# A change to a kernel

A Trainium2 kernel in raw Bass. Each change is traced through the code before it is run; then its result is given, and at the end why.

## The inputs

From the reference program:

~~~python
kernel_name = 'mk_sandwich_d2_jaxref_r8_1ccd9b'
~~~

The reference program's inputs, by name, type and shape:

~~~text
L0_attn_x: float32 [1, 1024, 256]
L0_attn_Wq: float32 [256, 256]
L0_attn_bq: float32 [256]
L0_attn_Bq: float32 [16, 256]
L0_attn_Aq: float32 [256, 16]
L0_attn_Wk: float32 [256, 256]
L0_attn_bk: float32 [256]
L0_attn_Bk: float32 [16, 256]
L0_attn_Ak: float32 [256, 16]
L0_attn_Wv: float32 [256, 256]
L0_attn_bv: float32 [256]
L0_attn_Bv: float32 [16, 256]
L0_attn_Av: float32 [256, 16]
L0_attn_Wo: float32 [256, 256]
L0_attn_bo: float32 [256]
L0_attn_Bo: float32 [16, 256]
L0_attn_Ao: float32 [256, 16]
L0_ffn_Wg: float32 [2, 256, 8]
L0_ffn_bg: float32 [2, 8]
L0_ffn_Wup: float32 [6, 256, 128]
L0_ffn_bup: float32 [6, 128]
L0_ffn_Wsw: float32 [6, 128, 128]
L0_ffn_bsw: float32 [6, 128]
L0_ffn_Wdn: float32 [6, 128, 256]
L0_ffn_bdn: float32 [6, 256]
L0_ffn_Wsu: float32 [256, 256]
L0_ffn_bsu: float32 [256]
L0_ffn_Wsa: float32 [128, 128]
L0_ffn_bsa: float32 [128]
L0_ffn_Wsd: float32 [256, 256]
L0_ffn_bsd: float32 [256]
L1_attn_Wq: float32 [256, 256]
L1_attn_Wk: float32 [256, 64]
L1_attn_Wv: float32 [256, 64]
L1_attn_Wo: float32 [256, 256]
L1_ffn_router_w: float32 [8, 256]
L1_ffn_gate_w: float32 [8, 512, 256]
L1_ffn_up_w: float32 [8, 512, 256]
L1_ffn_down_w: float32 [8, 256, 512]
~~~

## The kernel

This version passes the check below. Parts that the changes do not touch are left out, as marked.

~~~python
from contextlib import ExitStack
import numpy as np
import concourse.bass as bass
from concourse import mybir
F32 = mybir.dt.float32
F32R = mybir.dt.float32r
BF16 = mybir.dt.bfloat16
ALU = mybir.AluOpType
ACT = mybir.ActivationFunctionType
AX = mybir.AxisListType
P = 128
T = 1024
NT = T // P
HALF = 512
D = 256
NC = D // P
HEADS, HD = 16, 16
GROUPS, GH = 4, 4
PARTS = 3
# ... lines 20 to 29 left out
ROUNDS = 2
# ... lines 31 to 41 left out
def build(nc, a, out, ctx):
    K = 1024
# ... lines 44 to 48 left out
    A_, C_, D_, E_, F_, G_, H_, I_, J_ = (0, 24 * K, 56 * K, 80 * K, 96 * K, 105 * K, 129 * K, 177 * K, 189 * K)
    x_res = sb("x_res", [P, NT, D], F32, A_)
# ... lines 51 to 54 left out
    parts = [sb(f"parts{i}", [P, PARTS, T], BF16, D_ + 6 * K * i) for i in range(4)]
    qf = sb("qf", [P, 2, HALF], F32, E_)
    qd = sb("qd", [P, 2, HALF], F32, E_ + 4 * K)
# ... lines 58 to 66 left out
    lora = sb("lora", [16, 2, 4, D], F32, H_ + 16 * K)
# ... lines 68 to 73 left out
    ident = small("ident", [P, P], F32)
# ... lines 75 to 77 left out
    mask_raw = small("mask_raw", [P, 2, P], F32)
    mask_b = small("mask_b", [P, 2, P], BF16)
    tri = small("tri", [P, 8, 8], F32)
    bqk = small("bqk", [P, 2, NC], F32)
    bv_b = small("bv_b", [P, D], F32)
    bo_b = small("bo_b", [96, D], F32)
# ... lines 84 to 86 left out
    mv = small("mv", [P, NT, 2], F32)
    rstd = small("rstd", [P, NT], F32)
# ... lines 89 to 95 left out
    sel = small("sel", [96, 8, P], F32R)
    bst = small("bst", [96, D], F32R)
    bst_raw = small("bst_raw", [96, D], F32)
    b_up = small("b_up", [P, N0], F32)
    b_sw = small("b_sw", [P, N0], F32)
    b_sd = small("b_sd", [P, NC], F32)
    bg_b = small("bg_b", [P, ROUNDS, 8], F32)
    sel_raw = sb("sel_raw", [96, 8, P], F32, H_ + 28 * K)
# ... lines 104 to 150 left out
    PS = ctx.enter_context(nc.psum_tensor("PS", [P, 8, HALF], F32))
    sems = {}
    def sem(name):
        assert name not in sems, name
        sems[name] = ctx.enter_context(nc.semaphore(name))
        return sems[name]
    class Stage:
        @staticmethod
        def sync(sp):
            pass
        @staticmethod
        def gpsimd(pool):
            pass
        @staticmethod
        def scalar(act):
            pass
        @staticmethod
# ... lines 168 to 208 stand in the diff
    stages.append(Start)
    POWER_STEPS = 4
# ... lines 211 to 221 stand in the diff
            dve.wait_ge(self.stat, self.stat0 + 8 * hf + 4)
            for t in range(4 * hf, 4 * hf + 4):
                dve.bn_aggr(mv[:, t, :], stats[:, t, :]).then_inc(self.stat, 1)
        def power(self, pool, hf):
            ts = slice(4 * hf, 4 * hf + 4)
            steps = self.pool0 + POWER_STEPS * hf
            pool.wait_ge(self.stat, self.stat0 + 8 * hf + 8)
            pool.wait_ge(s_cst_b, 1)
            pool.tensor_scalar(rstd[:, ts], mv[:, ts, 1], EPS, None, ALU.add).then_inc(self.step, 1)
            pool.wait_ge(self.step, steps + 1)
            pool.tensor_tensor(rstd[:, ts], rstd[:, ts], mhalf[:, ts], ALU.pow).then_inc(self.step, 1)
            pool.tensor_scalar(nmean[:, ts], mv[:, ts, 0], -1.0, None, ALU.mult).then_inc(self.step, 1)
            pool.wait_ge(self.step, steps + 3)
            pool.tensor_tensor(nmean[:, ts], nmean[:, ts], rstd[:, ts], ALU.mult).then_inc(self.step, 1)
        def apply(self, act, hf, src, dst):
            act.wait_ge(self.step, self.pool0 + POWER_STEPS * (hf + 1))
# ... lines 238 to 246 stand in the diff
        s_lo = sem(tag + "_lo") if transposed else None
        s_keep = sem(tag + "_kept") if keep else None
        class Norms(Stage):
            x, hi, lo, kept = s_new, s_hi, s_lo, s_keep
            @staticmethod
            def vector(dve):
                if src:
                    for hf in range(2):
                        wait_src(dve, hf)
                        post.moments(dve, hf, src)
                for hf in range(2):
                    if src:
                        for t in range(4 * hf, 4 * hf + 4):
                            dve.wait_ge(post.y, post.y0 + t + 1)
                            dve.tensor_tensor(x_res[:, t, :], x_res[:, t, :], work[:, t, :], ALU.add).then_inc(s_new, 1)
                        dve.wait_ge(s_new, 4 * hf + 4)
                    else:
# ... lines 264 to 277 stand in the diff
            @staticmethod
            def gpsimd(pool):
                for n in (post, pre):
                    if n:
                        for hf in range(2):
                            n.power(pool, hf)
# ... lines 284 to 292 stand in the diff
                                                 work[:, 4 * hf + i, P * c:P * c + P], ident[:])
                            m.then_inc(s_t, 1)
            @staticmethod
            def scalar(act):
                if src:
# ... lines 298 to 319 stand in the diff
    def w0(m, lo):
        if m == 3:
            return wo_lo if lo else wo_hi
# ... lines 323 to 342 stand in the diff
                   .then_inc(s_wlo, 1)
        @staticmethod
        def scalar(act):
# ... lines 346 to 352 stand in the diff
            pool.wait_ge(s_cst_b, 1)
            pool.wait_ge(Norm.step, 2 * POWER_STEPS)
            pool.memset(vaug[:], 1.0).then_inc(s_cst_b, 1)
            pool.wait_ge(s_cst_b, 2)
# ... lines 357 to 362 stand in the diff
            pool.wait_ge(s_cst_b, 5)
            pool.tensor_copy(mask_b[:], mask_raw[:]).then_inc(s_cst_b, 1)
            pool.wait_ge(s_cst_b, 6)
            pool.tensor_copy(sel[:], sel_raw[:]).then_inc(s_cst_b, 1)
            pool.wait_ge(s_cst_b, 7)
            pool.tensor_copy(bo_st[:], bo_b[:]).then_inc(s_cst_b, 1)
            pool.wait_ge(s_cst_b, 8)
# ... lines 370 to 375 stand in the diff
        k = 0
        for c in range(chunks):
            for w, x in ((w_hi, x_hi), (w_lo, x_hi), (w_hi, x_lo)):
# ... lines 379 to 381 left out
    def split_parts(tag, units):
        s_f = sem(tag + "_f32")
        s_p1, s_d, s_p2, s_p3 = (sem(tag + x) for x in ("_part1", "_rest", "_part2", "_part3"))
        class Split:
            f, p1, d, p2, p3 = s_f, s_p1, s_d, s_p2, s_p3
            @staticmethod
            def free(eng, n):
                if n >= 2:
                    eng.wait_ge(s_p1, n - 1)
                    eng.wait_ge(s_d, n - 1)
            @staticmethod
            def act_first(act, n):
                dst, hf = units[n]
                act.wait_ge(s_f, n + 1)
                act.activation(dst[:, 0, HALF * hf:HALF * hf + HALF], qf[:, n % 2, :], ACT.Copy).then_inc(s_p1, 1)
            @staticmethod
            def act_second(act, n):
                dst, hf = units[n]
# ... lines 400 to 411 stand in the diff
            def dve_second(dve, n):
                dst, hf = units[n]
                dve.wait_ge(s_p2, n + 1)
                dve.wait_ge(s_d, n + 1)
                dve.tensor_tensor(dst[:, 2, HALF * hf:HALF * hf + HALF], qd[:, n % 2, :],
                                  dst[:, 1, HALF * hf:HALF * hf + HALF], ALU.subtract).then_inc(s_p3, 1)
        return Split
    units0 = [(op, m, hf) for m in range(2) for op in range(2) for hf in range(2)]
    split0 = split_parts("qk0", [(parts[2 * m + op], hf) for op, m, hf in units0])
    s_qk0 = sem("qk0_product")
# ... lines 422 to 427 stand in the diff
            pe.wait_ge(s_wlo, 3)
# ... lines 429 to 435 stand in the diff
                        lambda c: xhi[:, c, h], lambda c: xlo[:, c, h], NC).then_inc(s_qk0, 1)
            for n in range(NT):
                t = slice(P * n, P * n + P)
                if n >= 4:
                    pe.wait_ge(s_vaug0, n - 3)
                product(pe, PS[:, (6, 7, 2, 3)[n % 4], 0:D], lambda c: xhi[:, c, t], lambda c: xlo[:, c, t],
                        lambda c: wqkv_hi[:, 2, c, :], lambda c: wqkv_lo[:, 2, c, :], NC).then_inc(s_v0, 1)
        @staticmethod
        def scalar(act):
# ... lines 445 to 461 stand in the diff
            dve.wait_ge(s_cst_b, CONSTS)
            for n in range(NT):
                dve.wait_ge(s_v0, n + 1)
                dve.tensor_tensor(vaug[:, n, 0:HEADS * VW].rearrange("p (h w) -> p h w", w=VW)[:, :, 0:HD],
                                  PS[:, (6, 7, 2, 3)[n % 4], 0:D].rearrange("p (h w) -> p h w", w=HD),
# ... lines 467 to 479 stand in the diff
            tstart.append(len(steps))
            for kt in range(4 * (qh + 1) if causal else NT):
                steps.append((u, kt, max(0, P * kt - HALF * qh) if causal else 0))
        tstart.append(len(steps))
        NS = len(steps)
        tiles, send = [], []
        for u, (g, qh) in enumerate(units):
            for hl in range(GH):
                for qt in range(4):
                    keys = P * (4 * qh + qt + 1) if causal else T
                    for kh in range(-(-keys // HALF)):
                        tiles.append((u, hl, qt, kh, min(HALF, keys - HALF * kh)))
            send.append(len(tiles))
# ... lines 493 to 512 left out
        def operands(eng, g):
            eng.wait_ge(s_ld[g % 2], (g // 2 + 1) * (per_q + (0 if k_once else per_k)) + (per_k if k_once else 0)
                        if (not k_once or g % 2 == 0) else (g // 2 + 1) * per_q)
            if k_once and g % 2 == 1:
                eng.wait_ge(s_ld[0], per_q + per_k)
        def load(sp, g):
# ... lines 519 to 524 left out
            if not k_once or g == 0:
                for i in range(SLOTS):
                    sp.dma_start(ka[g % 2][HD * i:HD * i + HD, :, :],
                                 scr_k[m, K_SLOT[i], off:off + 64, :].rearrange("(h d) t -> d h t", h=GH))\
# ... lines 529 to 533 left out
        class Att(Stage):
# ... lines 535 to 537 left out
            @staticmethod
            def sync(sp):
                def scratch(m):
# ... lines 541 to 546 stand in the diff
                    sp.wait_ge(s_nmE, v + 1)
                    for p in range(PARTS):
                        sp.dma_start(qa[g % 2][KS + p:KS + p + 1, qh, :, :].rearrange("p h c -> p (h c)")
                                     .rearrange("p (r c) -> p r c", c=P),
                                     nmt[16 * p:16 * p + 16, v % 2, :]).then_inc(s_nmR[v % 2], 16)
                    if qh == 0 and 1 <= g <= 2:
                        scratch(1)
                        sp.wait_ge(s_T, 2 * tstart[2 * g])
                        load(sp, g + 1)
            @staticmethod
            def gpsimd(pool):
                for v in range(len(units)):
# ... lines 559 to 565 left out
                    pool.tensor_tensor(nmf[:, b, :], nmd[:, b, :], nmp[:, b, 0, :], ALU.subtract).then_inc(s_nm, 1)
# ... lines 567 to 569 left out
                    pool.tensor_tensor(nmp[:, b, 2, :], nmf[:, b, :], nmp[:, b, 1, :], ALU.subtract).then_inc(s_nm, 1)
# ... lines 571 to 573 left out
            def tensor(pe):
# ... lines 575 to 617 left out
                pe.wait_ge(s_cst_b, CONSTS)
# ... lines 619 to 721 left out
    def out_projection(tag, att, wo_ready, bias):
        s_t = sem(tag + "_transposed")
        s_hi = sem(tag + "_hi")
        s_lo = sem(tag + "_lo")
        s_o = sem(tag + "_product")
        class Out(Stage):
            ready = s_o
            @staticmethod
            def tensor(pe):
                for hf in range(2):
                    pe.wait_ge(att.attn_ready, 7 + hf)
                    for c in range(NC):
                        for i in range(4):
                            m = pe.transpose(PS[:, 2 * hf + c, P * i:P * i + P],
                                             attn[:, 4 * hf + i, P * c:P * c + P], ident[:])
                        m.then_inc(s_t, 1)
                wo_ready(pe)
                for n in range(NT):
                    t = slice(P * n, P * n + P)
                    pe.wait_ge(s_lo, 2 * (n // 4) + 2)
                    m = product(pe, bank_tile(n), lambda c: xhi[:, c, t], lambda c: xlo[:, c, t],
                                lambda c: wo_hi[:, c, :], lambda c: wo_lo[:, c, :], NC, stop=bias is None)
                    if bias is not None:
                        m = pe.matmul(bank_tile(n), sel[:, 0, :], bias[:], start=False, stop=True)
                    m.then_inc(s_o, 1)
# ... lines 747 to 753 left out
            def vector(dve):
                for k in range(4):
                    hf, c = divmod(k, 2)
                    dve.wait_ge(s_hi, k + 1)
                    dve.tensor_tensor(xlo[:, c, HALF * hf:HALF * hf + HALF], PS[:, k, :],
                                      xhi[:, c, HALF * hf:HALF * hf + HALF].bitcast(F32), ALU.subtract).then_inc(s_lo, 1)
# ... lines 760 to 779 left out
    def split_f0(pool, v):
# ... lines 781 to 783 left out
        for n in range(2 * (v - 1), min(2 * v, len(f0_chunks))):
# ... lines 785 to 790 left out
            pool.wait_ge(s_wf, 2 * n + 1)
            pool.tensor_tensor(lo, raw, hi.bitcast(F32), ALU.subtract).then_inc(s_wf, 1)
            pool.wait_ge(s_wf, 2 * n + 2)
# ... lines 794 to 800 stand in the diff
    work0 = sb("work0", [P, NT, D], F32, 70 * K)
    post0 = pre_f0 = norms("to_f0", work0, bank_tile, lambda dve, hf: dve.wait_ge(out0.ready, 4 * hf + 4), keep=res_t)
    stages.append(post0)
    last_x = post0.x
    def before(dve, step, logit, gt, eq, n):
        lj = logit[:].unsqueeze(2).broadcast_to([P, n, 8, 8])
        li = logit[:].unsqueeze(3).broadcast_to([P, n, 8, 8])
        dve.tensor_tensor(gt[:], lj, li, ALU.is_gt).then_inc(step.sem, 1)
        dve.tensor_tensor(eq[:], lj, li, ALU.is_equal).then_inc(step.sem, 1)
        step.wait(dve, 2)
        dve.tensor_tensor(eq[:], eq[:], tri[:].unsqueeze(1).broadcast_to([P, n, 8, 8]), ALU.mult).then_inc(step.sem, 1)
        step.wait(dve, 1)
        dve.tensor_tensor(gt[:], gt[:], eq[:], ALU.add).then_inc(step.sem, 1)
        step.wait(dve, 1)
    class Steps:
        def __init__(self, s, at=0):
            self.sem, self.at = s, at
        def wait(self, eng, k):
            self.at += k
            eng.wait_ge(self.sem, self.at)
    def stack_weights(dve, step, w, st):
        dve.tensor_copy(st[:, :, 0:8], w[:]).then_inc(step.sem, 1)
        step.wait(dve, 1)
        dve.tensor_tensor(st[:, :, 32:40], w[:], st[:, :, 0:8].bitcast(F32), ALU.subtract).then_inc(step.sem, 1)
        dve.tensor_copy(st[:, :, 64:72], st[:, :, 0:8].bitcast(F32)).then_inc(step.sem, 1)
        step.wait(dve, 2)
    NQ = 2 * ROUNDS
# ... lines 828 to 853 left out
    def gate_slot(q):
        return max(0, N0 * q - 1)
# ... lines 856 to 863 left out
    def sum_slot(k):
        q, r = divmod(k - ULAG - N0 + 1, N0)
        return q if r == 0 and 0 <= q < NQ else None
    class Ffn0(Stage):
        @staticmethod
        def sync(sp):
            sp.dma_start(wg_sb[:], a["w_g0"]).then_inc(s_wgl, 16)
        @staticmethod
        def tensor(pe):
            def gate(q):
# ... lines 874 to 880 stand in the diff
                    pe.wait_ge(s_wbe, E0 * q)
                for i in range(4):
                    for c in range(NC):
                        m = pe.matmul(PS[:, 7, 8 * i:8 * i + 8], (xc_t if r else res_t)[:, c, HALF * hf + P * i:HALF * hf + P * i + P],
                                      wg_sb[:, r, c, :], start=c == 0, stop=c == NC - 1)
                m.then_inc(s_gm, 1)
            def rows(q):
                pe.wait_ge(s_gs, GSTEPS * (q + 1))
                for i in range(4):
                    m = pe.transpose(PS[0:96, 7, P * i:P * i + P], wst[:, i, :].bitcast(F32), ident[:])
                m.then_inc(s_gT, 1)
            def spread(q, e):
# ... lines 893 to 896 left out
                pe.matmul(PS[:, 7, :], sel[:, e, :], wt0[:, q % 2, :], start=True, stop=True).then_inc(s_wbm, 1)
            def up(k):
                q, n = divmod(k, N0)
                hf = q % 2
                if n == 0:
                    if q < 2:
                        pe.wait_ge(pre_f0.lo, 2 * hf + 2)
                    else:
                        pe.wait_ge(s_xl, 2 * (q - 1))
                if k >= 4:
                    pe.wait_ge(s_g, k - 3)
                h = slice(HALF * hf, HALF * hf + HALF)
                product(pe, PS[:, k % 4, :], lambda c: w_up_hi[:, n, c, :], lambda c: w_up_lo[:, n, c, :],
                        lambda c: xhi[:, c, h], lambda c: xlo[:, c, h], NC).then_inc(s_up, 1)
            def inner(k):
                n = k % N0
                pe.wait_ge(s_hlo, k + 1)
# ... lines 914 to 917 left out
            def down(k):
# ... lines 919 to 922 left out
                for m in range(NC):
                    mm = product(pe, PS[:, 5 + m, :], lambda c: w_dn_hi[:, n, P * m:P * m + P],
                                 lambda c: w_dn_lo[:, n, P * m:P * m + P], lambda c: g_hi[:, k % 3, :],
                                 lambda c: g_lo[:, k % 3, :], 1, start=n == 0, stop=False)
                    if n == N0 - 1:
                        mm = pe.matmul(PS[:, 5 + m, :], bst[:, P * m:P * m + P], wt0[:, q % 2, :], start=False, stop=True)
                mm.then_inc(s_dn, 1)
# ... lines 930 to 937 stand in the diff
                        if k == spread_slot(q, e):
# ... lines 939 to 944 stand in the diff
                    for e in range(0, E0, 2):
                        if k == spread_slot(q, e):
# ... lines 947 to 950 left out
        def scalar(act):
            def keep_spread(k, first):
                for q in range(NQ):
# ... lines 954 to 996 left out
        def vector(dve):
            dve.memset(wst[:].bitcast(F32), 0.0).then_inc(s_f0c, 1)
            dve.tensor_copy(bst[:], bst_raw[:]).then_inc(s_f0c, 1)
# ... lines 1000 to 1003 left out
            def gate(q, part):
# ... lines 1005 to 1008 left out
                if part == 0:
# ... lines 1010 to 1012 left out
                    dve.tensor_tensor(gl[:], PS[:, 7, 0:32].rearrange("p (t e) -> p t e", e=8),
                                      bg_b[:, r, :].unsqueeze(1).broadcast_to([P, 4, 8]), ALU.add).then_inc(s_gs, 1)
# ... lines 1015 to 1138 left out
    def attn1_load(pool):
        pool.wait_ge(s_wf, F0_SPLIT)
        pool.dma_start(stage[:, 0:at], a["w_a1"]).then_inc(s_a1_ld, 16)
        pool.wait_ge(post0.x, NT)
        pool.dma_start(rope[:], a["rope"]).then_inc(s_rope, 16)
    def attn1_hi(dve, n):
        c, w, hi, lo = a1_chunks[n]
        if n == 0:
            dve.wait_ge(s_a1_ld, 16)
            dve.wait_ge(post0.x, NT)
        dve.tensor_copy(hi, stage[:, c:c + w]).then_inc(s_a1h, 1)
    def attn1_lo(pool, n):
        c, w, hi, lo = a1_chunks[n]
        pool.wait_ge(s_a1h, n + 1)
        pool.tensor_tensor(lo, stage[:, c:c + w], hi.bitcast(F32), ALU.subtract).then_inc(s_a1, 1)
# ... lines 1154 to 1158 left out
            def tensor(pe):
                for t in range(NT):
                    if t % 4 == 0:
                        wait_src(pe, t // 4)
                    for c in range(NC):
                        m = pe.transpose(bank_tile(t)[:, P * c:P * c + P],
                                         src_t[:, c, P * t:P * t + P], ident[:])
                    m.then_inc(s_t, 1)
        return Back
    if UPTO >= 2:
        stages.append(Ffn0)
        back0 = tokens_again("f0", xc_t, lambda pe, hf: pe.wait_ge(s_acc, 2 * NQ))
        stages.append(back0)
        work_f0 = sb("work_f0", [P, NT, D], F32, 70 * K)
        post_f0 = pre1 = norms("to_attn1", work_f0, bank_tile, lambda dve, hf: dve.wait_ge(back0.ready, 4 * hf + 4))
        stages.append(post_f0)
# ... lines 1175 to 1177 left out
    split1 = split_parts("qk1", [(parts[part_of[op, m]], hf) for op, m, hf in units1])
    s_qk1 = sem("qk1_product")
    s_cos, s_sin = sem("qk1_cos"), sem("qk1_sin")
    s_v1 = sem("v1_product")
# ... lines 1182 to 1187 stand in the diff
            pe.wait_ge(s_a1, len(a1_chunks))
            for n, (op, m, hf) in enumerate(units1):
                pe.wait_ge(pre1.lo, 2 * hf + 2)
                if n >= 2:
                    pe.wait_ge(s_sin, n - 1)
                h = slice(HALF * hf, HALF * hf + HALF)
                for r in range(2):
                    if op == "q":
                        hi, lo = (lambda c: w1q_hi[:, r, c, P * m:P * m + P]), (lambda c: w1q_lo[:, r, c, P * m:P * m + P])
                    else:
                        hi, lo = (lambda c: w1k_hi[:, r, c, :]), (lambda c: w1k_lo[:, r, c, :])
                    mm = product(pe, PS[:, 4 + 2 * (n % 2) + r, :], hi, lo, lambda c: xhi[:, c, h], lambda c: xlo[:, c, h], NC)
                mm.then_inc(s_qk1, 1)
            for n in range(NT):
                t = slice(P * n, P * n + P)
                mm = product(pe, PS[:, 2, 64 * n:64 * n + 64], lambda c: xhi[:, c, t], lambda c: xlo[:, c, t],
                             lambda c: w1v_hi[:, c, :], lambda c: w1v_lo[:, c, :], NC)
            mm.then_inc(s_v1, 1)
# ... lines 1206 to 1213 left out
        def gpsimd(pool):
            pool.wait_ge(post_f0.x, NT)
# ... lines 1216 to 1219 left out
            for n in range(len(units1)):
                pool.wait_ge(s_sin, n + 1)
                split1.free(pool, n)
                pool.tensor_tensor(qf[:, n % 2, :], rot[:, n % 2, 0, :], rot[:, n % 2, 1, :], ALU.add)\
                    .then_inc(split1.f, 1)
        @staticmethod
        def vector(dve):
            dve.wait_ge(s_rope, 16)
            for n, (op, m, hf) in enumerate(units1):
                dve.wait_ge(s_qk1, n + 1)
                if n >= 2:
                    dve.wait_ge(split1.f, n - 1)
                h = slice(HALF * hf, HALF * hf + HALF)
                dve.tensor_tensor(rot[:, n % 2, 0, :], PS[:, 4 + 2 * (n % 2), :], rope[:, 0, h], ALU.mult).then_inc(s_cos, 1)
                dve.tensor_tensor(rot[:, n % 2, 1, :], PS[:, 5 + 2 * (n % 2), :], rope[:, 1, h], ALU.mult).then_inc(s_sin, 1)
                if n >= 1:
                    split1.dve_first(dve, n - 1)
                if n >= 2:
                    split1.dve_second(dve, n - 2)
            n = len(units1)
            split1.dve_first(dve, n - 1)
            split1.dve_second(dve, n - 2)
            split1.dve_second(dve, n - 1)
            dve.wait_ge(s_v1, 1)
            dve.wait_ge(s_a1c, 2)
            dve.tensor_copy(vaug[:, :, 0:GROUPS * VW].rearrange("p t (h w) -> p t h w", w=VW)[:, :, :, 0:HD],
# ... lines 1246 to 1254 stand in the diff
    def load_expert(eng, e):
        if e >= 2:
            eng.wait_ge(s_w1l, 3 * (e - 1))
        eng.dma_start(raw1[e % 2][:], a["w_f1"][e]).then_inc(s_w1_ld[e % 2], 16)
    def split_hi(eng, e, piece, on_scalar):
        c = slice(1024 * piece, 1024 * piece + 1024)
        if piece == 0:
            eng.wait_ge(s_w1_ld[e % 2], 16 * (e // 2 + 1))
        src, dst = raw1[e % 2][:, c], w1[e % 2][0][:, piece, :]
        if on_scalar:
            eng.activation(dst, src, ACT.Copy).then_inc(s_w1h, 1)
        else:
            eng.tensor_copy(dst, src).then_inc(s_w1h, 1)
    def split_lo(pool, e, piece):
        c = slice(1024 * piece, 1024 * piece + 1024)
        pool.wait_ge(s_w1h, 3 * e + piece + 1)
        pool.tensor_tensor(w1[e % 2][1][:, piece, :], raw1[e % 2][:, c], w1[e % 2][0][:, piece, :].bitcast(F32),
                           ALU.subtract).then_inc(s_w1l, 1)
    def early_experts(pool, v):
# ... lines 1274 to 1276 left out
        elif v == 1:
            pool.wait_ge(s_scr1[0], 32)
            pool.wait_ge(s_scr1[1], 16)
            load_expert(pool, 1)
        if v >= 2:
            split_hi(pool, (v - 2) // 3, (v - 2) % 3, False)
# ... lines 1283 to 1289 stand in the diff
        work1 = sb("work1", [P, NT, D], F32, 84 * K)
        post1 = pre_f1 = norms("to_f1", work1, bank_tile, lambda dve, hf: dve.wait_ge(out1.ready, 4 * hf + 4), keep=x1_t)
        stages.append(post1)
# ... lines 1293 to 1313 left out
    class Router(Stage):
        @staticmethod
        def sync(sp):
            sp.wait_ge(post1.x, NT)
            sp.dma_start(rw_sb[:], a["w_r1"]).then_inc(s_rwl, 16)
        @staticmethod
        def tensor(pe):
            pe.wait_ge(s_rwl, 16)
            pe.wait_ge(pre_f1.kept, 4)
            for t in range(NT):
                for c in range(NC):
                    m = pe.matmul(PS[:, 4, 8 * t:8 * t + 8], x1_t[:, c, P * t:P * t + P], rw_sb[:, c, :],
                                  start=c == 0, stop=c == NC - 1)
            m.then_inc(s_rm, 1)
            pe.wait_ge(s_rs, RSTEPS)
            pe.wait_ge(pre_f1.lo, 4)
            for hf in range(2):
                for i in range(4):
                    m = pe.transpose(PS[0:96, 5 + hf, P * i:P * i + P], wst1[:, 4 * hf + i, :].bitcast(F32), ident[:])
                m.then_inc(s_rT, 1)
            for n in range(2 * E1):
                e, hf = divmod(n, 2)
                pe.wait_ge(s_rE, hf + 1)
                if n >= 4:
                    k = (n - 4) // 2 + 1
                    pe.wait_ge(s_w1a if n % 2 == 0 else s_w1d, k)
                pe.matmul(PS[:, n % 4, :], sel[:, e, :], wt1[:, HALF * hf:HALF * hf + HALF], start=True, stop=True)\
                  .then_inc(s_w1m, 1)
# ... lines 1342 to 1352 left out
        def vector(dve):
# ... lines 1354 to 1363 left out
            dve.tensor_reduce(r_m[:], r_e[:], AX.X, ALU.add).then_inc(s_rs, 1)
# ... lines 1365 to 1383 left out
    class Ffn1(Stage):
        @staticmethod
        def tensor(pe):
            def gate_up(k):
                e, r = divmod(k, 2 * I1)
                hf, i = divmod(r, I1)
                h = slice(HALF * hf, HALF * hf + HALF)
                if r == 0:
                    pe.wait_ge(s_w1l, 3 * e + 3)
                hi, lo = w1[e % 2]
                for j, (s_done, bank, s_used) in enumerate(((s_ga, 4, s_f1s), (s_u, 6, s_f1g))):
                    if k >= 2:
                        pe.wait_ge(s_used, k - 1)
                    elif k == 0:
                        pe.wait_ge(s_w1a, E1)
                        pe.wait_ge(s_w1d, E1)
                        pe.wait_ge(s_rE, 2)
                    product(pe, PS[:, bank + k % 2, :], lambda c: hi[:, j, 512 * c + P * i:512 * c + P * i + P],
                            lambda c: lo[:, j, 512 * c + P * i:512 * c + P * i + P],
                            lambda c: xhi[:, c, h], lambda c: xlo[:, c, h], NC).then_inc(s_done, 1)
            def down(k):
                e, r = divmod(k, 2 * I1)
                hf, i = divmod(r, I1)
                hi, lo = w1[e % 2]
                pe.wait_ge(s_f1l, k + 1)
                for m in range(NC):
                    mm = product(pe, PS[:, 2 * hf + m, :], lambda c: hi[:, 2, D * i + P * m:D * i + P * m + P],
                                 lambda c: lo[:, 2, D * i + P * m:D * i + P * m + P],
                                 lambda c: m_ghi[:, k % 3, :], lambda c: m_glo[:, k % 3, :], 1,
                                 start=e == 0 and i == 0, stop=e == E1 - 1 and i == I1 - 1)
                mm.then_inc(s_f1d, 1)
            for k in range(NK1 + DLAG):
                if k < NK1:
                    gate_up(k)
                if k >= DLAG:
                    down(k - DLAG)
# ... lines 1420 to 1443 left out
        def vector(dve):
            for k in range(NK1):
# ... lines 1446 to 1450 left out
                dve.tensor_tensor(m_g[:, k % 2, :], PS[:, 6 + k % 2, :], m_sw[:, k % 3, :], ALU.mult).then_inc(s_f1g, 1)
# ... lines 1452 to 1457 left out
        def gpsimd(pool):
            pool.wait_ge(s_w1a, E1)
            pool.wait_ge(s_w1d, E1)
            for k in range(NK1):
# ... lines 1462 to 1469 left out
                pool.tensor_tensor(m_sw[:, k % 3, :], m_s[:, k % 3, :],
                                   wb1[:, e, HALF * (r // I1):HALF * (r // I1) + HALF], ALU.mult).then_inc(s_f1p, 1)
                if e + 1 < E1 and e >= 1 and r in (3, 5, 7):
                    split_lo(pool, e + 1, (r - 3) // 2)
    if UPTO >= 4:
# ... lines 1475 to 1479 left out
        post_f1 = norms("to_out", work_f1, bank_tile, lambda dve, hf: dve.wait_ge(back1.ready, 4 * hf + 4),
# ... lines 1481 to 1484 left out
    class Store(Stage):
        @staticmethod
        def sync(sp):
            for hf in range(2):
                sp.wait_ge(last_x, 4 * hf + 4)
                sp.dma_start(out.rearrange("(t p) d -> p t d", p=P)[:, 4 * hf:4 * hf + 4, :],
                             x_res[:, 4 * hf:4 * hf + 4, :]).then_inc(s_out, 16)
            sp.wait_ge(s_out, 32)
# ... lines 1493 to 1495 left out
    def _(sp):
        for stage_of in stages:
            stage_of.sync(sp)
    @block.gpsimd
    def _(pool):
        for stage_of in stages:
            stage_of.gpsimd(pool)
    @block.scalar
    def _(act):
        for stage_of in stages:
            stage_of.scalar(act)
    @block.vector
# ... lines 1508 to 1514 stand in the diff
            stage_of.tensor(pe)
def host(inputs):
    f = lambda n: np.ascontiguousarray(np.asarray(inputs[n]))
    A = "L0_attn_"
    d = {"x": f(A + "x").reshape(T, D)}
    d["w_attn0"] = np.stack([f(A + "W" + m).T for m in "qkvo"])
    d["lora"] = np.stack([np.stack([f(A + "A" + m).T for m in "qkvo"]), np.stack([f(A + "B" + m) for m in "qkvo"])])
    d["bqk"] = np.stack([f(A + "b" + m).reshape(NC, P).T for m in "qk"], axis=1)
    d["bvo"] = np.stack([f(A + "bv"), f(A + "bo")])
    d["ident"] = np.eye(P, dtype=np.float32)
# ... lines 1525 to 1577 left out
~~~

## The check

Each version is built for the chip and then run in the instruction-level simulator with its race detector on. The run must end, and the outputs must be finite and agree with the reference within bounds. A version can fail by a data race, a semaphore race, a deadlock, NaN or inf, wrong values, a read of memory that it has not written, or a refusal by the build. The simulator fills memory that was never written with NaN and refuses most reads of bytes that still belong to an earlier tile. The race detector takes semaphore waits and drains, with what follows from them, as order. Queue order serves between TensorE's matmuls and transposes, except in the row-tile case below; on another engine it does not order a compute instruction's write after an earlier compute instruction's read, whatever the distance. It also counts as data races, when nothing orders them, two engines on one PSUM bank and 32-partition quadrant, reads included; two matmuls from different row tiles of one tiling mode into one bank and quadrant; and two Pool instructions in which different Q7 cores both read or both write the same 16 partitions, the cores being counted from each operand's start partition. A wait on an engine's compute instruction covers its earlier compute instructions. Most reads of SBUF or PSUM bytes last written under another tensor's name are refused, padding included.

## Change 1, to the kernel above

~~~diff
--- before.py
+++ after.py
@@ -168,41 +168,49 @@
         def vector(dve):
             pass
         @staticmethod
-        def vector_lo(dve):
-            pass
-        @staticmethod
         def tensor(pe):
             pass
     stages = []
     scr_q = nc.dram_tensor("scr_q", [2, PARTS, P, T], BF16).ap()
     scr_k = nc.dram_tensor("scr_k", [2, PARTS, P, T], BF16).ap()
-    s_x = sem("x_loaded")
+    s_x = [sem(f"x_loaded{hf}") for hf in range(2)]
+    s_lr = sem("adapters_loaded")
+    s_id = sem("identity_loaded")
+    s_lora = sem("lora_product")
     s_cst = sem("consts_loaded")
     s_w0 = sem("attn0_weights_loaded")
     s_cst_b = sem("consts_ready")
-    CONSTS, LOADED = 9, 16 * 12
+    CONSTS, LOADED = 9, 16 * 11
     class Start(Stage):
         @staticmethod
         def sync(sp):
+            sp.dma_start(lora[:], a["lora"].rearrange("k m r o -> r k m o")).then_inc(s_lr, 16)
             for hf in range(2):
                 sp.dma_start(x_res[:, 4 * hf:4 * hf + 4, :],
-                             a["x"].rearrange("(t p) d -> p t d", p=P)[:, 4 * hf:4 * hf + 4, :]).then_inc(s_x, 16)
-            sp.dma_start(lora[:], a["lora"].rearrange("k m r o -> r k m o")).then_inc(s_w0, 16)
+                             a["x"].rearrange("(t p) d -> p t d", p=P)[:, 4 * hf:4 * hf + 4, :]).then_inc(s_x[hf], 16)
             sp.dma_start(wraw[:], a["w_attn0"].rearrange("m (c p) o -> p m c o", p=P)).then_inc(s_w0, 16)
+            sp.dma_start(bqk[:], a["bqk"]).then_inc(s_cst, 16)
+            sp.dma_start(bv_b[:], a["bvo"][0:1, :].broadcast_to([P, D])).then_inc(s_cst, 16)
+            sp.dma_start(bo_b[:], a["bvo"][1:2, :].broadcast_to([96, D])).then_inc(s_cst, 16)
+            sp.dma_start(mask_raw[:], a["masks"]).then_inc(s_cst, 16)
+            sp.dma_start(tri[:], a["tri"]).then_inc(s_cst, 16)
+            sp.dma_start(sel_raw[:], a["sel"]).then_inc(s_cst, 16)
+            sp.dma_start(bst_raw[:], a["b_dn0"]).then_inc(s_cst, 16)
+            sp.dma_start(b_up[:], a["b_up0"]).then_inc(s_cst, 16)
+            sp.dma_start(b_sw[:], a["b_sw0"]).then_inc(s_cst, 16)
+            sp.dma_start(b_sd[:], a["b_sd0"]).then_inc(s_cst, 16)
+            sp.dma_start(bg_b[:], a["b_g0"].broadcast_to([P, ROUNDS, 8])).then_inc(s_cst, 16)
         @staticmethod
         def scalar(act):
-            act.dma_start(ident[:], a["ident"]).then_inc(s_cst, 16)
-            act.dma_start(bqk[:], a["bqk"]).then_inc(s_cst, 16)
-            act.dma_start(bv_b[:], a["bvo"][0:1, :].broadcast_to([P, D])).then_inc(s_cst, 16)
-            act.dma_start(bo_b[:], a["bvo"][1:2, :].broadcast_to([96, D])).then_inc(s_cst, 16)
-            act.dma_start(mask_raw[:], a["masks"]).then_inc(s_cst, 16)
-            act.dma_start(tri[:], a["tri"]).then_inc(s_cst, 16)
-            act.dma_start(sel_raw[:], a["sel"]).then_inc(s_cst, 16)
-            act.dma_start(bst_raw[:], a["b_dn0"]).then_inc(s_cst, 16)
-            act.dma_start(b_up[:], a["b_up0"]).then_inc(s_cst, 16)
-            act.dma_start(b_sw[:], a["b_sw0"]).then_inc(s_cst, 16)
-            act.dma_start(b_sd[:], a["b_sd0"]).then_inc(s_cst, 16)
-            act.dma_start(bg_b[:], a["b_g0"].broadcast_to([P, ROUNDS, 8])).then_inc(s_cst, 16)
+            act.dma_start(ident[:], a["ident"]).then_inc(s_id, 16)
+        @staticmethod
+        def tensor(pe):
+            pe.wait_ge(s_lr, 16)
+            for m in range(4):
+                for c in range(NC):
+                    mm = pe.matmul(PS[:, 4 + m, D * c:D * c + D], lora[:, 1, m, P * c:P * c + P], lora[:, 0, m, :],
+                                   start=True, stop=True)
+                mm.then_inc(s_lora, 1)
         @staticmethod
         def gpsimd(pool):
             pool.memset(mhalf[:], -0.5).then_inc(s_cst_b, 1)
@@ -211,11 +219,15 @@
     class Norm:
         stat = sem("norm_stats")
         step = sem("norm_power")
-        y = sem("norm_done")
-        norms = 0
-        def __init__(self):
-            self.stat0, self.pool0, self.y0 = 2 * NT * Norm.norms, 2 * POWER_STEPS * Norm.norms, NT * Norm.norms
+        y = sem("norm_done_by_act")
+        y_dve = sem("norm_done_by_dve")
+        norms = act_tiles = dve_tiles = 0
+        def __init__(self, act_tiles):
+            self.stat0, self.pool0, self.y0 = 2 * NT * Norm.norms, 2 * POWER_STEPS * Norm.norms, Norm.act_tiles
+            self.y0_dve = Norm.dve_tiles
             Norm.norms += 1
+            Norm.act_tiles += act_tiles
+            Norm.dve_tiles += NT - act_tiles
         def moments(self, dve, hf, src):
             for t in range(4 * hf, 4 * hf + 4):
                 dve.bn_stats(stats[:, t, :], src(t)).then_inc(self.stat, 1)
@@ -238,9 +250,15 @@
             for t in range(4 * hf, 4 * hf + 4):
                 act.activation(dst(t), src(t), ACT.Identity, bias=nmean[:, t:t + 1], scale=rstd[:, t:t + 1])\
                    .then_inc(self.y, 1)
-    def norms(tag, work, src=None, wait_src=None, wait_x=None, transposed=True, keep=None):
-        post = Norm() if src else None
-        pre = Norm() if transposed else None
+        def apply_dve(self, dve, hf, src, dst):
+            dve.wait_ge(self.step, self.pool0 + POWER_STEPS * hf + 2)
+            for t in range(4 * hf, 4 * hf + 4):
+                dve.tensor_scalar(dst(t), src(t), mv[:, t, 0:1], rstd[:, t:t + 1], ALU.subtract, ALU.mult)\
+                   .then_inc(self.y_dve, 1)
+    def norms(tag, work, src=None, wait_src=None, wait_x=None, transposed=True, keep=None,
+              split_later=False):
+        post = Norm(NT) if src else None
+        pre = Norm(NT // 2) if transposed else None
         s_new = sem(tag + "_x")
         s_t = sem(tag + "_transposed") if transposed else None
         s_hi = sem(tag + "_hi") if transposed else None
@@ -264,14 +282,16 @@
                         wait_x(dve, hf)
                     if transposed:
                         pre.moments(dve, hf, lambda t: x_res[:, t, :])
-            @staticmethod
-            def vector_lo(dve):
+                if transposed:
+                    pre.apply_dve(dve, 1, lambda t: x_res[:, t, :], lambda t: work[:, t, :])
+                    if not split_later:
+                        Norms.split(dve)
+            @staticmethod
+            def split(dve):
                 for hf in range(2 if transposed else 0):
                     for c in range(NC):
                         k = 2 * hf + c
                         dve.wait_ge(s_hi, k + 1)
-                        if keep:
-                            dve.wait_ge(s_keep, k + 1)
                         dve.tensor_tensor(xlo[:, c, HALF * hf:HALF * hf + HALF], PS[:, k, :],
                                           xhi[:, c, HALF * hf:HALF * hf + HALF].bitcast(F32), ALU.subtract)\
                            .then_inc(s_lo, 1)
@@ -284,9 +304,12 @@
             @staticmethod
             def tensor(pe):
                 if transposed:
-                    pe.wait_ge(s_cst, LOADED)
+                    pe.wait_ge(s_id, 16)
                     for hf in range(2):
-                        pe.wait_ge(pre.y, pre.y0 + 4 * hf + 4)
+                        if hf == 0:
+                            pe.wait_ge(pre.y, pre.y0 + 4)
+                        else:
+                            pe.wait_ge(pre.y_dve, pre.y0_dve + 4)
                         for c in range(NC):
                             for i in range(4):
                                 m = pe.transpose(PS[:, 2 * hf + c, P * i:P * i + P],
@@ -298,22 +321,26 @@
                     for hf in range(2):
                         post.apply(act, hf, src, lambda t: work[:, t, :])
                 if transposed:
+                    if wait_x:
+                        wait_x(act, 0)
+                    pre.apply(act, 0, lambda t: x_res[:, t, :], lambda t: work[:, t, :])
                     for hf in range(2):
-                        pre.apply(act, hf, lambda t: x_res[:, t, :], lambda t: work[:, t, :])
-                        for c in range(NC):
-                            k = 2 * hf + c
+                        for k in (2 * hf, 2 * hf + 1):
+                            c = k % 2
                             act.wait_ge(s_t, k + 1)
                             act.activation(xhi[:, c, HALF * hf:HALF * hf + HALF], PS[:, k, :], ACT.Copy)\
                                .then_inc(s_hi, 1)
-                            if keep:
+                        if keep:
+                            for k in (2 * hf, 2 * hf + 1):
+                                c = k % 2
+                                act.wait_ge(s_lo, k + 1)
                                 act.activation(keep[:, c, HALF * hf:HALF * hf + HALF], PS[:, k, :], ACT.Copy)\
                                    .then_inc(s_keep, 1)
         return Norms
     def bank_tile(t):
         return PS[:, 4 + t // 2, D * (t % 2):D * (t % 2) + D]
     xn = sb("xn", [P, NT, D], F32, G_ + 12 * K)
-    pre0 = norms("pre0", xn, wait_x=lambda dve, hf: dve.wait_ge(s_x, 32))
-    s_lora = sem("lora_product")
+    pre0 = norms("pre0", xn, wait_x=lambda eng, hf: eng.wait_ge(s_x[hf], 16), split_later=True)
     s_weff = sem("w_eff")
     s_whi = sem("w_eff_hi")
     s_wlo = sem("w_eff_lo")
@@ -323,20 +350,13 @@
         return (wqkv_lo if lo else wqkv_hi)[:, m, :, :]
     class Weights0(Stage):
         @staticmethod
-        def tensor(pe):
-            pe.wait_ge(s_w0, 32)
-            for m in range(4):
-                for c in range(NC):
-                    mm = pe.matmul(PS[:, 4 + m, D * c:D * c + D], lora[:, 1, m, P * c:P * c + P], lora[:, 0, m, :],
-                                   start=True, stop=True)
-                mm.then_inc(s_lora, 1)
-        @staticmethod
         def vector(dve):
-            dve.wait_ge(s_w0, 32)
+            dve.wait_ge(s_w0, 16)
             for m in range(4):
                 dve.wait_ge(s_lora, m + 1)
                 dve.scalar_tensor_tensor(weff[:, m, :, :], PS[:, 4 + m, :].rearrange("p (c o) -> p c o", c=NC), 0.5,
                                          wraw[:, m, :, :], ALU.mult, ALU.add).then_inc(s_weff, 1)
+            pre0.split(dve)
             for m in range(4):
                 dve.wait_ge(s_whi, m + 1)
                 dve.tensor_tensor(w0(m, 1)[:], weff[:, m, :, :], w0(m, 0)[:].bitcast(F32), ALU.subtract)\
@@ -346,7 +366,6 @@
             for m in range(4):
                 act.wait_ge(s_weff, m + 1)
                 act.activation(w0(m, 0)[:], weff[:, m, :, :], ACT.Copy).then_inc(s_whi, 1)
-    stages.append(Weights0)
     class Constants(Stage):
         @staticmethod
         def gpsimd(pool):
@@ -357,6 +376,7 @@
             pool.memset(ka[0][96:99, :, :], 1.0).then_inc(s_cst_b, 1)
             pool.wait_ge(s_cst_b, 3)
             pool.memset(ka[1][96:99, :, :], 1.0).then_inc(s_cst_b, 1)
+            pool.wait_ge(s_id, 16)
             pool.wait_ge(s_cst, LOADED)
             pool.wait_ge(s_cst_b, 4)
             pool.tensor_copy(ident_b[:], ident[:]).then_inc(s_cst_b, 1)
@@ -370,6 +390,7 @@
             pool.tensor_tensor(bo_st[32:64, :], bo_b[32:64, :], bo_st[32:64, :].bitcast(F32), ALU.subtract)\
                 .then_inc(s_cst_b, 1)
     stages.append(pre0)
+    stages.append(Weights0)
     stages.append(Constants)
     def product(pe, ps, w_hi, w_lo, x_hi, x_lo, chunks, start=True, stop=True):
         n = 3 * chunks
@@ -400,12 +421,15 @@
                 act.wait_ge(s_d, n + 1)
                 act.activation(dst[:, 1, HALF * hf:HALF * hf + HALF], qd[:, n % 2, :], ACT.Copy).then_inc(s_p2, 1)
             @staticmethod
-            def dve_first(dve, n):
-                dst, hf = units[n]
+            def dve_free(dve, n):
                 dve.wait_ge(s_p1, n + 1)
                 if n >= 2:
                     dve.wait_ge(s_p2, n - 1)
                     dve.wait_ge(s_p3, n - 1)
+            @staticmethod
+            def dve_first(dve, n):
+                dst, hf = units[n]
+                Split.dve_free(dve, n)
                 dve.tensor_tensor(qd[:, n % 2, :], qf[:, n % 2, :], dst[:, 0, HALF * hf:HALF * hf + HALF],
                                   ALU.subtract).then_inc(s_d, 1)
             @staticmethod
@@ -422,6 +446,10 @@
     s_v0 = sem("v0_product")
     s_vaug0 = sem("v0_ready")
     s_scr0 = [sem(f"qk0_in_scratch{m}") for m in range(2)]
+    def store_parts0(sp, m):
+        for op, scr in enumerate((scr_q, scr_k)):
+            sp.wait_ge(split0.p3, 4 * m + 2 * op + 2)
+            sp.dma_start(scr[m].rearrange("s p t -> p s t"), parts[2 * m + op][:]).then_inc(s_scr0[m], 16)
     class Project0(Stage):
         @staticmethod
         def tensor(pe):
@@ -429,7 +457,7 @@
             for n, (op, m, hf) in enumerate(units0):
                 pe.wait_ge(pre0.lo, 2 * hf + 2)
                 if n >= 2:
-                    pe.wait_ge(split0.f, n - 1)
+                    pe.wait_ge(split0.d, n - 1)
                 h = slice(HALF * hf, HALF * hf + HALF)
                 product(pe, PS[:, 4 + n % 2, :],
                         lambda c: wqkv_hi[:, op, c, P * m:P * m + P], lambda c: wqkv_lo[:, op, c, P * m:P * m + P],
@@ -445,17 +473,18 @@
             act.wait_ge(s_cst, LOADED)
             for n, (op, m, hf) in enumerate(units0):
                 act.wait_ge(s_qk0, n + 1)
-                split0.free(act, n)
-                act.activation(qf[:, n % 2, :], PS[:, 4 + n % 2, :], ACT.Identity, bias=bqk[:, op, m:m + 1])\
-                   .then_inc(split0.f, 1)
-                split0.act_first(act, n)
+                act.activation(parts[2 * m + op][:, 0, HALF * hf:HALF * hf + HALF], PS[:, 4 + n % 2, :], ACT.Identity,
+                               bias=bqk[:, op, m:m + 1]).then_inc(split0.p1, 1)
                 if n >= 1:
                     split0.act_second(act, n - 1)
             split0.act_second(act, len(units0) - 1)
         @staticmethod
         def vector(dve):
-            for n in range(len(units0)):
-                split0.dve_first(dve, n)
+            for n, (op, m, hf) in enumerate(units0):
+                split0.dve_free(dve, n)
+                dve.scalar_tensor_tensor(qd[:, n % 2, :], PS[:, 4 + n % 2, :], bqk[:, op, m:m + 1],
+                                         parts[2 * m + op][:, 0, HALF * hf:HALF * hf + HALF], ALU.add, ALU.subtract)\
+                   .then_inc(split0.d, 1)
                 if n >= 1:
                     split0.dve_second(dve, n - 1)
             split0.dve_second(dve, len(units0) - 1)
@@ -467,13 +496,9 @@
                                   bv_b[:].rearrange("p (h w) -> p h w", w=HD), ALU.add).then_inc(s_vaug0, 1)
         @staticmethod
         def sync(sp):
-            for m in range(2):
-                for op, scr in enumerate((scr_q, scr_k)):
-                    n = 4 * m + 2 * op + 2
-                    sp.wait_ge(split0.p3, n)
-                    sp.dma_start(scr[m].rearrange("s p t -> p s t"), parts[2 * m + op][:]).then_inc(s_scr0[m], 16)
+            store_parts0(sp, 0)
     stages.append(Project0)
-    def attention(tag, causal, s_scr, scr_count, v_ready, kv_heads, extra_pool=None):
+    def attention(tag, causal, s_scr, scr_count, v_ready, kv_heads, store_rest, extra_pool=None):
         units = [(g, qh) for g in range(GROUPS) for qh in range(2)]
         steps, tstart = [], []
         for u, (g, qh) in enumerate(units):
@@ -541,6 +566,7 @@
                     sp.wait_ge(s_scr[m], scr_count[m])
                 scratch(0)
                 load(sp, 0)
+                store_rest(sp, 1)
                 load(sp, 1)
                 for v in range(len(units)):
                     g, qh = units[v]
@@ -794,7 +820,7 @@
             if n == 3:
                 pool.dma_start(stage[:], a["w_f0"][:, 2048:5120]).then_inc(s_wf_ld[1], 16)
     F0_SPLIT = 20
-    att0 = attention("att0", False, s_scr0, (32, 32), lambda pe: pe.wait_ge(s_vaug0, NT), HEADS, split_f0)
+    att0 = attention("att0", False, s_scr0, (32, 32), lambda pe: pe.wait_ge(s_vaug0, NT), HEADS, store_parts0, split_f0)
     stages.append(att0)
     out0 = out_projection("out0", att0, lambda pe: pe.wait_ge(s_wlo, 4), bo_st)
     stages.append(out0)
@@ -874,7 +900,8 @@
                 r, hf = divmod(q, 2)
                 if q == 0:
                     pe.wait_ge(s_wgl, 16)
-                    pe.wait_ge(pre_f0.kept, 4)
+                if q < 2:
+                    pe.wait_ge(pre_f0.kept, 2 * q + 2)
                 elif q >= 2:
                     pe.wait_ge(s_acc, 2 * (q - 1))
                 if q >= 1:
@@ -930,8 +957,6 @@
             pe.wait_ge(s_wf, F0_SPLIT)
             for k in range(NK0 + ULAG):
                 for q in range(NQ):
-                    if k == gate_slot(q):
-                        gate(q)
                     if k == rows_slot(q):
                         rows(q)
                     for e in range(1, E0, 2):
@@ -939,6 +964,9 @@
                             spread(q, e)
                 if k < NK0:
                     up(k)
+                for q in range(NQ):
+                    if k == gate_slot(q):
+                        gate(q)
                 if 1 <= k <= NK0:
                     inner(k - 1)
                 for q in range(NQ):
@@ -1182,6 +1210,10 @@
     s_vaug1 = sem("v1_ready")
     s_scr1 = [sem(f"qk1_in_scratch{m}") for m in range(2)]
     s_a1c = sem("attn1_constants")
+    def store_parts1(sp, m):
+        for i, (scr, n) in enumerate(((scr_q, 2), (scr_k, 4)) if m == 0 else ((scr_q, 6),)):
+            sp.wait_ge(split1.p3, n)
+            sp.dma_start(scr[m].rearrange("s p t -> p s t"), parts[2 * m + i][:]).then_inc(s_scr1[m], 16)
     class Project1(Stage):
         @staticmethod
         def tensor(pe):
@@ -1246,9 +1278,7 @@
                             PS[:, 2, :].rearrange("p (t h w) -> p t h w", t=NT, w=HD)).then_inc(s_vaug1, 1)
         @staticmethod
         def sync(sp):
-            for i, (scr, m, n) in enumerate(((scr_q, 0, 2), (scr_k, 0, 4), (scr_q, 1, 6))):
-                sp.wait_ge(split1.p3, n)
-                sp.dma_start(scr[m].rearrange("s p t -> p s t"), parts[i][:]).then_inc(s_scr1[m], 16)
+            store_parts1(sp, 0)
     s_w1_ld = [sem(f"ffn1_weights_loaded{b}") for b in range(2)]
     s_w1h = sem("ffn1_weights_hi")
     s_w1l = sem("ffn1_weights_lo")
@@ -1283,7 +1313,7 @@
             split_lo(pool, (v - 2) // 3, (v - 2) % 3)
     if UPTO >= 3:
         stages.append(Project1)
-        att1 = attention("att1", True, s_scr1, (32, 16), lambda pe: pe.wait_ge(s_vaug1, 1), GROUPS, early_experts)
+        att1 = attention("att1", True, s_scr1, (32, 16), lambda pe: pe.wait_ge(s_vaug1, 1), GROUPS, store_parts1, early_experts)
         stages.append(att1)
         out1 = out_projection("out1", att1, lambda pe: pe.wait_ge(s_a1, len(a1_chunks)), None)
         stages.append(out1)
@@ -1508,7 +1538,6 @@
     def _(dve):
         for stage_of in stages:
             stage_of.vector(dve)
-            stage_of.vector_lo(dve)
     @block.tensor
     def _(pe):
         for stage_of in stages:
~~~

### Trace

1. The hunks in order.
- `Start`: `s_x` becomes two semaphores; `s_lr`, `s_id` and an early `s_lora` are added; the constant loads move to SP, `LOADED` = 176; the adapter matmuls go into banks 4..7 in the first stage.
- `Norm`: `y` is split into `y` (ACT) and `y_dve`, with class counters; `apply_dve` is added.
- `norms`: ACT normalises tiles 0..3, DVE tiles 4..7; the split becomes `Norms.split`; the wait on `s_keep` is removed and ACT now waits on `s_lo` before each keep copy.
- `pre0`/`Weights0` change order; `pre0.split` runs after the four `weff` operations.
- `Constants`: adds a wait on `s_id`.
- `split_parts`/`Project0`: `qf` is dropped for layer 0, ACT writes part 1 from PSUM, DVE writes `qd` from PSUM.
- The scratch stores for m=1 move into the attention's SP stream.
- `Ffn0` gate: waits `kept` 2 or 4 by q; `gate(q)` moves after `up(k)`.
- The `vector_lo` calls are removed.

2. Start counts. SP issues bqk, bv_b, bo_b, mask_raw, tri, sel_raw, bst_raw, b_up, b_sw, b_sd and bg_b: 11 on `s_cst`, and 16*11 = 176 agrees. `s_w0` has one load and DVE waits 16. The adapter matmuls wait `s_lr` 16, and DVE waits `s_lora` m+1 before bank 4+m. The two halves of `x` each have their own semaphore, so no partial count mixes. Closed.

3. Does `apply_dve` read `rstd` too early? For half 1 it waits `pool0 + 4 + 2`. Pool increments add, pow, mult, mult per half, so +6 is the pow of half 1. It uses (x - mean) * rstd from `mv` and needs no `nmean`. `mv` of half 1 was done before Pool began (`stat0 + 16`). With a residual source, `work` tiles 4..7 were read by DVE's own add; `dve.wait_ge(s_new, 8)` stands between that read and the new write. Closed.

4. Counters. `post` adds 8 to `act_tiles`, `pre` adds 4 and 4. PE waits `y0 + 4` for half 0 and `y0_dve + 4` for half 1. ACT applies `post` before `pre`, in the order of construction. `to_out` is left with its post alone if not transposed. Closed.

5. Does any cycle arise in `pre0`? DVE: moments 0 and 1, `apply_dve`, then weff 0..3, then the split. ACT: apply 0, then hi k=0..3 after `s_t`, whose second half needs only `y_dve`; then whi. The split needs hi 4; wlo needs whi, which needs weff, done earlier. PE goes Start, transposes, then `s_wlo` 3. No cycle.

6. `Project0`. n=0: PE writes bank 4; ACT reads it and increments p1; DVE waits p1 ≥ 1, then reads bank 4, so the two readers are ordered. n=2: PE waits `d` ≥ 1, hence DVE and ACT have finished with bank 4. n=7: PE waits `d` ≥ 6, unit 5 in bank 5, right. `qd` slot n%2 is guarded by p2 and p3 ≥ n-1. A DVE PSUM input with an SBUF `qd` output is legal, with one tensor from PSUM. Bank 6 for V was last read by weff, which `s_wlo` 3 follows. Closed.

7. Stores. m=0 waits p3 2 and 4 (layer 0), and m=1 waits 6 and 8; scratch counts remain 32 and 32. In layer 1, m=1 uses `parts[2]`, as before, at p3 6. SP issues it after `load(sp, 0)`, ahead of `scratch(1)`. The body of `load` is partly left out, but group 0 reads from m=0. No printed cycle.

8. Keep copies inside `norms`. For half 0 with `keep`, ACT does hi 0 (bank 0), hi 1 (bank 1), waits lo ≥ 1, keep 0 (bank 0), waits lo ≥ 2, keep 1 (bank 1). DVE: hi ≥ 1, bank 0; hi ≥ 2, bank 1. DVE in bank 1 beside ACT in bank 0 is a pair of different banks. The lo wait orders the two readers of each bank, so the stage is sound internally. No deadlock either: DVE no longer waits on ACT's keep.

9. Reversing that order changes what `lo` proves. Formerly lo k+1 implied kept k+1; now it does not. Who reuses banks 0..3 on `lo` alone? `Router` waits `pre_f1.kept` 4 before anything, and its bank 0..3 matmuls come later: closed. `Project0`, `Project1` follow norms without keep: closed. `Ffn0` follows `to_f0`, with `keep=res_t`, and remains.

10. `Ffn0` PE loop, k = 0: after `pe.wait_ge(s_wf, F0_SPLIT)`, the rows and spread for q=0 cannot precede `gate(0)`, as they depend on its result. Then `up(0)`: n == 0 and q == 0, so `pe.wait_ge(pre_f0.lo, 2)`; k >= 4 is false; it writes `PS[:, 0, :]`. Only afterwards comes `gate(0)` with `kept` ≥ 2. Is ACT's `keep` 0 read of bank 0 ordered before that write? It begins after lo ≥ 1, and lo 2 comes from DVE's bank 1 subtraction, which waits only hi 2. So lo may be 2 while keep 0 is still reading, or has not begun.

11. Could another wait of PE cover it? `s_wf` counts weight splits made by Pool and does not derive from the keep. The half 1 transposes wait `y_dve`, which DVE issues before the split. Nothing before `up(0)` derives from `s_keep`. In the old order `gate(0)` at slot 0 waited kept 4 ahead of `up(0)`; that cover is gone. The Trainium skill's PSUM page says two engines on one bank and quadrant collide, and that guarding is by bank. This is an unordered ACT read against a PE write on bank 0, and the data itself may be overwritten.

12. Later trips. `up(1)` in bank 1 follows `gate(0)`, kept ≥ 2: closed. `up(2)` and `up(3)` in banks 2 and 3 follow `inner(0)`, which waits `s_hlo` ≥ 1; the producer's lines are left out, though it plausibly follows ACT's FFN work, queued after all four keeps. Not relied on.

13. Weighing. Counts, the normalisation split and the projection all hold, and no cycle appears. The missing order is on bank 0 between `keep` 0 and `up(0)`, present on every schedule as far as order by semaphores goes. The forecast is a race report in the first feed-forward stage.

Verdict before the run: it fails with a data race (chance of passing: 7 in 100).

### Result

The version failed with a data race.

~~~text
PsumBankConflict: PSUM bank conflict (core 0): PE WRITE(PS) and the earlier Activation READ(PS) both use PSUM bank 0, partitions 0-31, and nothing orders them: the earlier instruction is Activation instruction #192 and engine PE is only synchronized with Activation instructions through #191.
Prior Instruction I-1712 : ACT Activation wait:S[to_f0_lo]>=1 out=[dt.float32@res_t_110_set:[[2048, 128], [1, 512]]] in=[dt.float32@PS_set:[[4096, 128], [1, 512]], 0, 1, 0] func=ActivationFunctionType.Copy  update:S[to_f0_kept]++1
Current Instruction I-7020 :  PE Matmult wait:S[to_f0_lo]>=2 out=[dt.float32@PS_set:[[4096, 128], [1, 512]]] in=[dt.float32r@xhi_50_set:[[2048, 128], [1, 512]], dt.float32r@w_up_hi_103_set:[[2048, 128], [1, 128]]] start_tensor_calc=True stop_tensor_calc=False tile_size=(128, 128) tile_position=(0, 0) 
~~~

## Trying a fix

Step 10 found this fault. Activation #192 (I-1712), waiting `to_f0_lo` >= 1 and incrementing `to_f0_kept`, is keep 0; PE's I-7020, waiting `to_f0_lo` >= 2, is `up(0)` on bank 0. Each first write to bank k needs `kept` >= k + 1, so the wait belongs in `up`.

~~~diff
--- before.py
+++ after.py
@@ -931,5 +931,7 @@
                     else:
                         pe.wait_ge(s_xl, 2 * (q - 1))
-                if k >= 4:
+                if k < 4:
+                    pe.wait_ge(pre_f0.kept, k + 1)
+                else:
                     pe.wait_ge(s_g, k - 3)
                 h = slice(HALF * hf, HALF * hf + HALF)
~~~

Keep k reads bank k and brings `kept` to k + 1, so `up(0)` to `up(3)` each follow the last ACT read of their bank. The keeps need only hi and lo, never a feed-forward matmul, so no cycle arises, and no count changes. The remaining risk lies in what the stop hid: `gate(q)` now comes after `rows(q)` within a trip, and `rows_slot` is left out. If the two slots never coincide, the version likely passes. Chance of passing: 84 in 100.

The patched version passed the check.

The run confirms that the four waits close the reported conflict and that no later fault, a deadlock over `rows` and `gate` included, shows in the simulator; the patched version was not run on a chip. It cures the fault: each of `up(0)` to `up(3)` now starts only after the keep copy of its own bank and the earlier keeps, and `up(0)` can still run beside keep 1. For `up(1)` the wait repeats what `gate(0)` gives. For `up(2)` and `up(3)` no run tested it alone. The printed lines show no other place to mend.

## Why change 1 failed

The deciding rule is the check's, and it is also in the Trainium skill's PSUM page: two engines on one bank and quadrant need an order. Before the change, DVE's `dve.wait_ge(s_keep, k + 1)` ahead of each `lo`, and `gate(0)` with kept 4 ahead of `up(0)`, gave it twice. That page says the chip raises `PSUM_COLLISION` and colliding reads mostly get wrong data; the hazard is real there, though whether the timing overlaps was not run.

The trace in hindsight. The trace's forecast was right, by the reported cause. Step 10 decided it, with step 9 supplying the loss of what `lo` proved; step 11 ruled out other cover.

Step 9 is false in "waits `pre_f1.kept` 4 before anything": `pe.wait_ge(s_rwl, 16)` comes first. Its conclusion holds, since kept 4 precedes every `Router` matmul.

Step 12 left the order of `up(2)` and `up(3)` open, because it turns on left-out lines; the patched version waits kept 3 and 4 there, so the doubt no longer matters. Its pass bears out, for the simulator only, the closed steps on counts, deadlock and the `Project0` banks.

To carry over. When two readers of a PSUM bank swap order, recheck every writer that waits on the reader which used to finish last. When a block containing a wait moves behind a write in the same queue, check whether that wait had been protecting the write.
